# A change to a kernel

A Trainium2 kernel in raw Bass for eight cores. Each change is traced through the code before it is run; then its result is given, and at the end why.

## The inputs

From the reference program:

~~~python
kernel_name = 'mk_seq_postln_d1_jaxref_1024_9d717e'
def setup_inputs(seed: int = 0):
    np.random.seed(seed)
    _w = jnp.asarray
    def _L0_attn_setup():
        import jax, jax.numpy as jnp
        import numpy as np
        import math
        NUM_RFS = 1024
        DIM = 1024
        OUT_DIM = 1024
        B, S = (4, 2048)
        def _rfs(xw, ab, AB, gs):
            dot_products = jnp.einsum('...d,rd->...r', xw, ab[:, None] * gs)
            correction = (0.5 * jnp.sum(xw * xw, axis=-1))[..., None] * (ab * ab)
            return 1.0 / math.sqrt(NUM_RFS) * AB * jnp.exp(dot_products - correction)
        key = jax.random.key(seed)
        k1, k2, k3, k4 = jax.random.split(key, 4)
        x = jax.random.normal(k1, (B, S, DIM), dtype=jnp.float32) * 0.03
        input_weights = jax.random.normal(k2, (OUT_DIM, DIM), dtype=jnp.float32) * 0.03
        xis = jax.random.uniform(k3, (NUM_RFS,), dtype=jnp.float32) * 0.5
        proj_matrix = jax.random.normal(k4, (NUM_RFS, DIM), dtype=jnp.float32)
        return {'x': x, 'input_weights': input_weights, 'xis': xis, 'proj_matrix': proj_matrix}
    _L0_attn_in = _L0_attn_setup()
    def _L0_ffn_setup():
        import jax, jax.numpy as jnp
        import numpy as np
        DIM = 1024
        HIDDEN = 3072
        SCALE = 1.0 / 127.0
        def _dequant(w_int, dtype):
            return w_int.astype(dtype) * jnp.asarray(SCALE, dtype)
        key = jax.random.key(seed)
        k_x, k_g, k_u, k_d = jax.random.split(key, 4)
        x = jax.random.normal(k_x, (4, 2048, DIM), dtype=jnp.float32)
        w_gate = jax.random.randint(k_g, (HIDDEN, DIM), -127, 128, dtype=jnp.int32)
        w_up = jax.random.randint(k_u, (HIDDEN, DIM), -127, 128, dtype=jnp.int32)
        w_down = jax.random.randint(k_d, (DIM, HIDDEN), -127, 128, dtype=jnp.int32)
        return {'x': x, 'w_gate': w_gate, 'w_up': w_up, 'w_down': w_down}
    _L0_ffn_in = _L0_ffn_setup()
    _d = {
        "L0_attn_x": _L0_attn_in["x"],
        "L0_attn_input_weights": _L0_attn_in["input_weights"],
        "L0_attn_xis": _L0_attn_in["xis"],
        "L0_attn_proj_matrix": _L0_attn_in["proj_matrix"],
        "L0_ffn_w_gate": _L0_ffn_in["w_gate"],
        "L0_ffn_w_up": _L0_ffn_in["w_up"],
        "L0_ffn_w_down": _L0_ffn_in["w_down"],
    }
    _x0 = _d["L0_attn_x"]
    _d["L0_attn_x"] = jax.random.normal(jax.random.fold_in(jax.random.key(seed), 1), (2, 8192, 1024), dtype=_x0.dtype)
    del _x0
    return _d
~~~

## The kernel

This version passes the check below. Lines that stand in the diff are not repeated here, as marked.

~~~python
import math
import numpy as np
import ml_dtypes
import concourse.bass as bass
import concourse.mybir as mybir
from concourse.bass_utils import run_bass_kernel_spmd
F32 = mybir.dt.float32
BF16 = mybir.dt.bfloat16
I8 = mybir.dt.int8
AF = mybir.ActivationFunctionType
OP = mybir.AluOpType
NCORES = 8
D = 1024
H = 3072
T = 2048
TILE = 512
NT = T // TILE
NM = T // 128
DK = D // 128
RC = D // 128
HC = H // 128
HP = HC // 2
LN32 = math.log(32.0)
KB = 1024
SLOT = 7 * 1024
A_BLOCK = {1: 4, 2: 5, 3: 0, 4: 1, 5: 6, 6: 3, 7: 2}
B_BLOCK = {1: 4, 2: 0, 3: 2, 4: 3, 5: 1, 6: 6, 7: 5}
SBUF0 = 16512
ENGINES = ("sync", "gpsimd", "vector", "scalar", "tensor")
class Prog:
    def __init__(self, nc):
        self.nc = nc
        self.q = {e: [] for e in ENGINES}
        self.sem = {}
        self.count = {}
        self.waited = {}
    def counter(self, name):
        if name not in self.sem:
            self.sem[name] = self.nc.alloc_semaphore(name)
            self.count[name] = 0
        return self.sem[name]
    def wait(self, eng, *tokens):
        for tok in tokens:
            if tok is None:
                continue
            name, val = tok
            if self.waited.get((eng, name), 0) >= val:
                continue
            self.waited[eng, name] = val
            self.q[eng].append(lambda e, h=self.sem[name], v=val: e.wait_ge(h, v))
    def run(self, eng, fn, *tokens):
        self.wait(eng, *tokens)
        self.q[eng].append(fn)
    def mark(self, eng, fn, *tokens, by=1, name=None):
        self.wait(eng, *tokens)
        name = name or "s_" + eng
        h = self.counter(name)
        self.count[name] += by
        self.q[eng].append(lambda e: fn(e).then_inc(h, by))
        return name, self.count[name]
    def dma(self, eng, name, dst, src, *tokens):
        return self.mark(eng, lambda e: e.dma_start(dst, src), *tokens, by=16, name=name)
def build_nc():
    nc = bass.Bass("TRN2", target_bir_lowering=False)
    xfm_h = nc.dram_tensor("xfm", [128, NT * 4096], F32, kind="ExternalInput")
    xtok_h = nc.dram_tensor("xtok", [T, D], F32, kind="ExternalInput")
    projT_h = nc.dram_tensor("projT", [128, 8192], F32, kind="ExternalInput")
    iwT_h = nc.dram_tensor("iwT", [128, 8192], F32, kind="ExternalInput")
    wgu_h = nc.dram_tensor("wgu", [128, HC * 2048], I8, kind="ExternalInput")
    wd_h = nc.dram_tensor("wd", [128, HC * 1024], I8, kind="ExternalInput")
    t_hbm = nc.dram_tensor("t_hbm", [128, 7, 6144], BF16, kind="Internal")
    x1_hbm = nc.dram_tensor("x1_hbm", [T, D], BF16, kind="Internal")
    xisc_h = nc.dram_tensor("xisc", [128, DK], F32, kind="ExternalInput")
    out_h = nc.dram_tensor("out", [T, D], F32, kind="ExternalOutput")
    p = Prog(nc)
    def at(name, kb, cols, dt):
# ... lines 77 to 83 stand in the diff
    lnst2 = at("lnst2", 1.375, 8 * 16, F32)
    proj = at("proj", 2, 8192, BF16)
    iw = at("iw", 18, 8192, BF16)
    xf = at("xf", 34, NT * 4096, BF16)
# ... lines 88 to 101 stand in the diff
    hact = at("hact", 58, HC * 2048, BF16)
# ... lines 103 to 108 stand in the diff
    xres = at("xres", 190, 8 * 1024, BF16)
    junk2 = at("junk2", 206, 512, BF16)
    P = nc.alloc_psum_tensor("P", [128, 8 * 512], F32)
    def bank(b, n=1):
        return P[:, b * 512:(b + n) * 512]
# ... lines 114 to 120 stand in the diff
    ld_x, ld_pj, ld_iw = {}, {}, {}
    def load_x(t, k):
        o = t * 4096 + k * 1024
        ld_x[t, k] = load(f"ld_x{t}{k}", xf[:, o:o + 1024], xfm_h[:, o:o + 1024])
    def load_pj(g, k):
        o = g * 4096 + k * 1024
        ld_pj[g, k] = load(f"ld_pj{g}{k}", proj[:, o:o + 1024], projT_h[:, o:o + 1024])
    for k in range(4):
        load_x(0, k)
        load_pj(0, k)
    t_ident = p.mark("gpsimd", lambda e: e.affine_select(
        ident[:, :], identsrc[:, :], [[-1, 128]], OP.is_equal, 0.0, base=0, channel_multiplier=1), t_src)
    for k in range(4):
# ... lines 134 to 171 stand in the diff
        s = n % 2
        ld_ring[n] = load(f"ld_ring{s}", ring[:, s * SLOT:s * SLOT + 4096],
                          wgu_h[:, ORDER[n] * 4096:(ORDER[n] + 1) * 4096], *tokens)
    def ring_sums(n, w):
        w_sum[n, w] = sums(lambda i: slot_block(n % 2, i, w * 512, w * 512 + 512), (ld_ring[n],), ["gpsimd"] * 5)
    ld_xt = {}
# ... lines 178 to 235 stand in the diff
    t_exp = {}
    def evict_exp(ps, sb, t_s, rc, width, out, t_mm):
        s = arg_n[0] % 2
        arg_n[0] += 1
        a = arg[:, s * 1024:s * 1024 + width]
        t_arg = p.mark("vector", lambda e: e.scalar_tensor_tensor(
            a, sb, xisc[:, rc:rc + 1], ps, OP.mult, OP.add), t_mm, t_s, t_xis, arg_used.get(s))
        t_out = p.mark("scalar", lambda e: e.activation(
            out, a, AF.Exp, bias=biasx[:, rc:rc + 1], scale=xisc[:, rc:rc + 1]), t_arg, t_bias)
        arg_used[s] = t_out
        return t_arg, t_out
    def feat_mm(rc, dk, t, b, g):
        lhsT = proj[:, g * 4096 + dk * 512 + (rc % 4) * 128:g * 4096 + dk * 512 + (rc % 4) * 128 + 128]
        rhs = xf[:, t * 4096 + dk * 512:t * 4096 + (dk + 1) * 512]
        fn = lambda e: e.matmul(bank(b), lhsT, rhs, start=(dk == 0), stop=(dk == DK - 1))
        w = (ld_x[t, dk // 2], ld_pj[g, dk // 2], freed[b] if dk == 0 else None)
        if dk == DK - 1:
            return p.mark("tensor", fn, *w)
        p.run("tensor", fn, *w)
        return None
    def feat_unit(t, g, mid=None):
        b0 = 4 * (unit[0] % 2)
        unit[0] += 1
        toks = {}
        for dk in range(DK):
            if dk == 6 and mid is not None:
                mid((b0 + 7) % 8)
            for j in range(4):
                toks[j] = feat_mm(4 * g + j, dk, t, b0 + j, g)
        return b0, toks
    def feat_evict(t, g, b0, toks):
        for j in range(4):
            rc = 4 * g + j
            o = (t % 2) * 512
            freed[b0 + j], t_exp[t, rc] = evict_exp(
                bank(b0 + j), sbc[:, o:o + 512], s_ready[t], rc, 512,
                fe[:, t * 4096 + rc * 512:t * 4096 + (rc + 1) * 512], toks[j])
            sbc_used[t] = freed[b0 + j]
    t_wexp = {}
    def w_mm(rc, dk, oh, b):
        lhsT = proj[:, (rc // 4) * 4096 + dk * 512 + (rc % 4) * 128:(rc // 4) * 4096 + dk * 512 + (rc % 4) * 128 + 128]
        rhs = iw[:, dk * 1024 + oh * 512:dk * 1024 + (oh + 1) * 512]
        fn = lambda e: e.matmul(bank(b), lhsT, rhs, start=(dk == 0), stop=(dk == DK - 1))
        w = (ld_iw[dk // 2], freed[b] if dk == 0 else None)
        if dk == DK - 1:
            return p.mark("tensor", fn, *w)
        p.run("tensor", fn, *w)
        return None
    def w_unit(n, mid=None):
        b0 = 4 * (unit[0] % 2)
        unit[0] += 1
        toks = {}
        for dk in range(DK):
            for j in range(2):
                for oh in range(2):
                    toks[j] = w_mm(2 * n + j, dk, oh, b0 + 2 * j + oh)
        if mid is not None:
            mid((b0 + 4) % 8 + 2)
        return b0, toks
    sw_ready = [None]
    def w_evict(n, b0, toks):
        for j in range(2):
            rc = 2 * n + j
# ... lines 299 to 342 stand in the diff
    feat_evict(3, 1, *u)
    t_mm1 = ("s_tensor", p.count["s_tensor"])
    ln_done = {}
    def ln_stats(n, z, t_z):
        c = 8 * (n % 8)
        col = lambda j: lnst[:, c + j:c + j + 1]
        t_m = p.mark("vector", lambda e: e.tensor_scalar_mul(col(1), col(0), -1.0 / D), t_z)
        t_m2 = p.mark("vector", lambda e: e.scalar_tensor_tensor(
            col(2), col(1), -1.0, col(1), OP.mult, OP.mult), t_m)
        t_v = p.mark("vector", lambda e: e.tensor_scalar_add(col(3), col(2), 1e-5), t_m2)
        t_s = p.mark("scalar", lambda e: e.activation(junk[:, :], z, AF.Square, accum_out=col(4)), t_z)
        t_l = p.mark("scalar", lambda e: e.activation(
            col(5), col(4), AF.Ln, bias=col(3), scale=1.0 / D), t_v, t_s)
        t_r = p.mark("scalar", lambda e: e.activation(col(6), col(5), AF.Exp, scale=-0.5), t_l)
        return col(1), col(6), t_r
    def attn_mm(i, oh, rc, b):
        t, m = divmod(i, 4)
        lhsT = fe[:, t * 4096 + rc * 512 + m * 128:t * 4096 + rc * 512 + (m + 1) * 128]
        rhs = wt[:, rc * 1024 + oh * 512:rc * 1024 + (oh + 1) * 512]
        fn = lambda e: e.matmul(bank(b), lhsT, rhs, start=(rc == 0), stop=(rc == RC - 1))
        w = (t_exp[t, rc], t_wexp[rc], freed[b] if rc == 0 else None)
        if rc == RC - 1 and oh == 1:
            return p.mark("tensor", fn, *w)
# ... lines 366 to 373 stand in the diff
        s = i % 3
        z = z1[:, s * 1024:(s + 1) * 1024]
        xt = xtok[:, (i % 4) * 1024:(i % 4 + 1) * 1024]
        c = 8 * (i % 8)
        t_z = p.mark("vector", lambda e: e.scalar_tensor_tensor(
            z, bank(b0, 2), 1.0, xt, OP.mult, OP.add, accum_out=lnst[:, c:c + 1]),
            tok, ld_xt[i], ln1.get(i - 3))
        freed[b0] = freed[b0 + 1] = t_z
        z1_read[i] = t_z
# ... lines 383 to 388 stand in the diff
        st_x1[i] = p.dma("sync", f"st_x1{i % 4}", x1_hbm[i * 128:(i + 1) * 128, :], x1k[:, o:o + 1024], ln1[i])
    t_x1t, turned, st_x1 = {}, {}, {}
    def turn(i, b):
        t, m = divmod(i, 4)
        pt = bank(b).bitcast(BF16)
        for dk in range(DK):
            fn = lambda e, dk=dk: e.transpose(
                pt[:, dk * 128:(dk + 1) * 128], x1k[:, (i % 4) * 1024 + dk * 128:(i % 4) * 1024 + (dk + 1) * 128], ident[:, :])
            if dk == DK - 1:
                tok = p.mark("tensor", fn)
            else:
                p.run("tensor", fn, ln1[i], t_ident, freed[b] if dk == 0 else None)
        turned[i] = tok
        dst = x1t[:, t * 4096:(t + 1) * 4096].rearrange("p (dk n) -> p dk n", dk=DK)[:, :, m * 128:(m + 1) * 128]
        src = pt.rearrange("p (dk n) -> p dk n", dk=DK)
        t_x1t[i] = freed[b] = p.mark("scalar", lambda e: e.activation(dst, src, AF.Copy), tok, t_mm1)
    x_op = {}
    def x_block(pr, i):
        if i < 4:
            row, col = ((0, 0), (1, 1), (0, 1), (1, 0))[i]
            o = (2 * pr + col) * 4096 + row * 2048
# ... lines 410 to 426 stand in the diff
    def hslot(s, half, tile):
        o = s * 4096 + half * 2048 + tile * 512
        return hact[:, o:o + 512]
    def product(k, n, pr, w, b, start, stop, *tokens):
        i, j = A_BLOCK[k], B_BLOCK[k]
        for dk in range(4):
            lhsT = slot_block(n % 2, i, w * 512 + dk * 128, w * 512 + (dk + 1) * 128)
            rhs = x_block(pr, j)[:, dk * 512:(dk + 1) * 512]
            fn = lambda e, dk=dk, lhsT=lhsT, rhs=rhs: e.matmul(
                bank(b), lhsT, rhs, start=(start and dk == 0), stop=(stop and dk == 3),
                skip_group_check=not start)
            if dk == 3:
                return p.mark("tensor", fn)
            p.run("tensor", fn, *w_sum[n, w][i], *x_op[pr][j], *tokens)
    def gate_up(u, n, pr, w):
        s = ORDER[n]
        bB, bC, bA, bZ = range(4 * w, 4 * w + 4)
        sc = 1.0 if w == 0 else 1.0 / 16129.0
        par = w * 2 + u % 2
        eb = ebuf[:, par * 512:(par + 1) * 512]
        wb = wbuf[:, par * 512:(par + 1) * 512]
        t4 = product(4, n, pr, w, bB, True, True, freed[bB])
        c4 = p.mark("scalar", lambda e: e.activation(eb, bank(bB), AF.Copy, scale=sc), t4, eb_free.get(par))
        t5 = product(5, n, pr, w, bC, True, True, freed[bC])
        e1 = p.mark("vector", lambda e: e.scalar_tensor_tensor(eb, bank(bC), -sc, eb, OP.mult, OP.add), t5, c4)
        t1 = product(1, n, pr, w, bA, True, True, freed[bA])
        e2 = p.mark("vector", lambda e: e.scalar_tensor_tensor(eb, bank(bA), sc, eb, OP.mult, OP.add), t1, e1)
        t6 = product(6, n, pr, w, bZ, True, True, freed[bZ])
        w1 = p.mark("vector", lambda e: e.scalar_tensor_tensor(
            wb, bank(bZ), sc, eb, OP.mult, OP.add), t6, e2, wb_free.get(par))
        freed[bZ] = w1
        t2 = product(2, n, pr, w, bB, False, True, c4)
        t3 = product(3, n, pr, w, bC, False, True, e1)
        t7 = product(7, n, pr, w, bA, True, True, e2)
        unit_pe[u] = t7
        h = {(i, j): hslot(s, i, 2 * pr + j) for i in range(2) for j in range(2)}
        late = (ln1[NM - 1],) + (tuple(st_x1[i] for i in range(NM - 4, NM)) + (turned[NM - 1],) if s == 0 else ())
        if w == 0:
            def silu(i, j, src, *tokens):
                return p.mark("scalar", lambda e: e.activation(h[i, j], src, AF.Silu, scale=1.0 / 127.0), *tokens)
            g21 = silu(1, 0, bank(bB), t2, *late)
            w2 = p.mark("vector", lambda e: e.scalar_tensor_tensor(wb, bank(bC), sc, wb, OP.mult, OP.add), t3, w1)
            g12 = silu(0, 1, bank(bC), t3, w2)
            w3 = p.mark("vector", lambda e: e.scalar_tensor_tensor(
                wb, bank(bB), -sc, wb, OP.mult, OP.add), t2, g21, w2)
            e3 = p.mark("vector", lambda e: e.scalar_tensor_tensor(eb, bank(bA), sc, eb, OP.mult, OP.add), t7, w1)
            wb_free[par] = silu(1, 1, wb, w3)
            eb_free[par] = silu(0, 0, eb, e3)
            freed[bB], freed[bC], freed[bA] = w3, g12, e3
            t_h[u] = eb_free[par]
            return
        sg = t_h[u]
        def mult(i, j, b, *tokens):
            return p.mark("vector", lambda e: e.scalar_tensor_tensor(
                h[i, j], bank(b), sc, h[i, j], OP.mult, OP.mult), sg, *tokens)
        h21 = mult(1, 0, bB, t2)
        w2 = p.mark("vector", lambda e: e.scalar_tensor_tensor(wb, bank(bC), sc, wb, OP.mult, OP.add), t3, w1)
        w3 = p.mark("vector", lambda e: e.scalar_tensor_tensor(wb, bank(bB), -sc, wb, OP.mult, OP.add), t2, w2)
        h12 = mult(0, 1, bC, t3)
        e3 = p.mark("vector", lambda e: e.scalar_tensor_tensor(eb, bank(bA), sc, eb, OP.mult, OP.add), t7, w1)
        wb_free[par] = p.mark("gpsimd", lambda e: e.tensor_tensor(h[1, 1], wb, h[1, 1], OP.mult), w3, sg)
        eb_free[par] = p.mark("gpsimd", lambda e: e.tensor_tensor(h[0, 0], eb, h[0, 0], OP.mult), e3, sg)
        freed[bB], freed[bC], freed[bA] = w3, h12, e3
        t_h[u] = (e3, eb_free[par])
    units = [(0, 0), (1, 0), (0, 1), (1, 1)] + [(n, pr) for n in range(2, HP) for pr in range(2)]
    for u, (n, pr) in enumerate(units):
# ... lines 493 to 506 stand in the diff
    def load_t(i):
# ... lines 508 to 515 stand in the diff
        o = ((1 - row) * 4096 if row else 0) + m * 1024
        o = row * 4096 + m * 1024
# ... lines 518 to 524 stand in the diff
        load_xr(0, 1, m)
    load_t(0)
    load_t(1)
    for m in range(4):
        load_xr(0, 0, m)
    load_t(2)
    s_op = {}
    s_used = {}
    def h_block(pr, i):
        row, col = ((0, 0), (1, 1), (0, 1), (1, 0))[i]
        return hact[:, :].rearrange("p (s h t n) -> p s h t n", s=HP, h=2, t=4)[:, :, col, 2 * pr + row, :]
    def s_sum(pr, o):
        i, j, op = {6: (0, 2, OP.add), 4: (0, 1, OP.add), 5: (3, 1, OP.add),
                    3: (3, 0, OP.subtract), 2: (2, 1, OP.subtract)}[o]
        if o < 4:
            dst = h_block(pr, o)
            behind = s_op[pr, {3: 5, 2: 6}[o]]
        else:
            b = o % 2 if o != 4 else 1
            b = {6: 0, 4: 1, 5: 0}[o]
            dst = sbuf[b][:, :].rearrange("p (s n) -> p s n", s=HP)
            behind = s_used.get(b) or unit_pe[last]
        a, c = h_block(pr, i), h_block(pr, j)
        s_op[pr, o] = p.mark("vector", lambda e: e.tensor_tensor(dst, a, c, op), behind, *h_done[pr])
    h_done = {0: t_h[last - 1], 1: t_h[last]}
    def s_view(pr, o):
        if o < 4:
            return h_block(pr, o)
        return sbuf[{6: 0, 4: 1, 5: 0}[o]][:, :].rearrange("p (s n) -> p s n", s=HP)
    def zq(row, col, m):
        o = m * 2048 + row * 1024 + col * 512
        return zd[:, o:o + 512]
    st_out = {}
    part = {}
    def lcol(row, m, j):
        c = 16 * (4 * row + m) + j
        return lnst2[:, c:c + 1]
    junk_used = [None]
    def square_half(row, col, m, tok):
        junk_used[0] = p.mark("scalar", lambda e: e.activation(
            junk2[:, :], zq(row, col, m), AF.Square, accum_out=lcol(row, m, 2 + col)), tok, junk_used[0])
        return junk_used[0]
    def norm_out(pr, row, m, t_a, t_early, early, late):
        col = lambda j: lcol(row, m, j)
        t_e = p.mark("vector", lambda e: e.tensor_scalar(
            col(4), col(2 + early), 1.0 / D, 1e-5, OP.mult, OP.add), t_early)
        t_q = square_half(row, late, m, t_a)
        t_m = p.mark("vector", lambda e: e.tensor_scalar(col(5), col(0), col(1), 1.0 / D, OP.add, OP.mult), t_a)
        t_n = p.mark("vector", lambda e: e.tensor_scalar(col(6), col(0), col(1), -1.0 / D, OP.add, OP.mult), t_a)
        t_v = p.mark("vector", lambda e: e.scalar_tensor_tensor(
            col(7), col(6), col(5), col(4), OP.mult, OP.add), t_n, t_e)
        t_l = p.mark("scalar", lambda e: e.activation(
            col(8), col(2 + late), AF.Ln, bias=col(7), scale=1.0 / D), t_v, t_q)
        t_r = p.mark("scalar", lambda e: e.activation(col(9), col(8), AF.Exp, scale=-0.5), t_l)
        z = zd[:, m * 2048 + row * 1024:m * 2048 + (row + 1) * 1024]
        t_o = p.mark("vector", lambda e: e.tensor_scalar(z, z, col(6), col(9), OP.add, OP.mult), t_r)
        i = 8 * pr + 4 * row + m
        st_out[pr, row, m] = p.dma("sync", f"st{row}{m}", out_h[i * 128:(i + 1) * 128, :], z, t_o)
    def add(out, b, sc, other, acc, *tokens):
        if acc is None:
            return p.mark("vector", lambda e: e.scalar_tensor_tensor(
                out, bank(b), sc, other, OP.mult, OP.add), *tokens)
        return p.mark("vector", lambda e: e.scalar_tensor_tensor(
            out, bank(b), sc, other, OP.mult, OP.add, accum_out=acc), *tokens)
    def pool(out, a, c, op, *tokens):
        return p.mark("gpsimd", lambda e: e.tensor_tensor(out, a, c, op), *tokens)
    zt = {}
    def down_evict(pr, k, m, b, tok):
        z11, z12, z21, z22 = zq(0, 0, m), zq(0, 1, m), zq(1, 0, m), zq(1, 1, m)
        x0, x1 = xr(0, m), xr(1, m)
        if k == 4:
            zt[m] = {21: add(z21, b, 1.0, x1[:, 0:512], None, tok, ld_xr[pr, 1, m], st_out.get((pr - 1, 1, m)))}
            freed[b] = zt[m][21]
            return
        q = zt[m]
        if k == 5:
            q[12] = add(z12, b, 1.0, x0[:, 512:1024], None, tok, ld_xr[pr, 0, m], st_out.get((pr - 1, 0, m)))
            q[11] = add(z11, b, -1.0, z21, None, q[21])
            freed[b] = q[11]
        elif k == 1:
            q[11] = freed[b] = add(z11, b, 1.0, z11, None, tok, q[11])
        elif k == 3:
            q[12] = freed[b] = add(z12, b, 1.0, z12, lcol(0, m, 1), tok, q[12])
            q["q12"] = square_half(0, 1, m, q[12])
            q[22] = pool(z22, z11, z12, OP.add, q[11], q[12])
            t = pool(z11, z11, x0[:, 0:512], OP.add, q[22])
            q[11] = pool(z11, z11, x1[:, 0:512], OP.subtract, t)
            t = pool(z22, z22, x0[:, 512:1024], OP.subtract, q[22])
            q[22] = xr_done[pr, m] = pool(z22, z22, x1[:, 512:1024], OP.add, t)
        elif k == 7:
            q[11] = freed[b] = add(z11, b, 1.0, z11, lcol(0, m, 0), tok, q[11])
            norm_out(pr, 0, m, q[11], q["q12"], 1, 0)
        elif k == 2:
            q[21] = freed[b] = add(z21, b, 1.0, z21, lcol(1, m, 0), tok, q[21])
            q["q21"] = square_half(1, 0, m, q[21])
            q[22] = pool(z22, z22, z21, OP.subtract, q[22], q[21])
        else:
            q[22] = freed[b] = add(z22, b, 1.0, z22, lcol(1, m, 1), tok, q[22])
            norm_out(pr, 1, m, q[22], q["q21"], 0, 1)
    def down(i):
        pr, k = i // 7, SEQ[i % 7]
        o = A_BLOCK[k]
        ready = s_op[pr, o] if o > 1 else None
        view = s_view(pr, o)
        t_b = tbuf[i % 3]
        for m in range(4):
            b = (4 * i + m) % 8
            for s in range(HP):
                lhsT = view[:, s, m * 128:(m + 1) * 128]
                rhs = t_b[:, s * 512:(s + 1) * 512]
                fn = lambda e, lhsT=lhsT, rhs=rhs, s=s, b=b: e.matmul(
                    bank(b), lhsT, rhs, start=(s == 0), stop=(s == HP - 1))
                if s == HP - 1:
                    tok = p.mark("tensor", fn)
                elif s == 0:
                    p.run("tensor", fn, ld_t[i], ready, *h_done[pr], freed[b])
                else:
                    p.run("tensor", fn)
            down_evict(pr, k, m, b, tok)
        t_pe[i] = tok
        if o in (6, 4, 5):
            s_used[{6: 0, 4: 1, 5: 0}[o]] = tok
        if i + 3 < 14:
            load_t(i + 3)
    s_sum(0, 6)
    for i in range(14):
        pr, k = i // 7, SEQ[i % 7]
        down(i)
        if k == 4:
            s_sum(pr, 4)
        elif k == 5:
            s_sum(pr, 2)
        elif k == 1:
            s_sum(pr, 5)
        elif k == 3:
            s_sum(pr, 3)
        elif k == 2 and pr == 0:
            s_sum(1, 6)
            for m in range(4):
                load_xr(1, 1, m)
                load_xr(1, 0, m)
    p.wait("sync", *st_out.values())
    with nc.Block() as block:
        @block.sync
        def _(e):
            for f in p.q["sync"]:
                f(e)
        @block.gpsimd
        def _(e):
            for f in p.q["gpsimd"]:
                f(e)
        @block.vector
        def _(e):
            for f in p.q["vector"]:
                f(e)
        @block.scalar
        def _(e):
            for f in p.q["scalar"]:
                f(e)
        @block.tensor
        def _(e):
            for f in p.q["tensor"]:
                f(e)
    return nc
_NC_CACHE = None
def _get_nc():
    global _NC_CACHE
    if _NC_CACHE is None:
        _NC_CACHE = build_nc()
    return _NC_CACHE
def kernel(L0_attn_x, L0_attn_input_weights, L0_attn_xis, L0_attn_proj_matrix,
           L0_ffn_w_gate, L0_ffn_w_up, L0_ffn_w_down):
    x = np.asarray(L0_attn_x, dtype=np.float32)
    iw = np.asarray(L0_attn_input_weights, dtype=np.float32)
    xis = np.asarray(L0_attn_xis, dtype=np.float32)
    proj = np.asarray(L0_attn_proj_matrix, dtype=np.float32)
    wg = np.asarray(L0_ffn_w_gate, dtype=np.int32)
    wu = np.asarray(L0_ffn_w_up, dtype=np.int32)
    wd = np.asarray(L0_ffn_w_down, dtype=np.int32)
    def pack(mT, nchunk):
        f = mT.shape[1]
        return np.ascontiguousarray(
            mT.reshape(nchunk, 128, f).transpose(1, 0, 2).reshape(128, nchunk * f))
    xr = x.reshape(16384, D)
    xfmT = xr.T
    projT = np.ascontiguousarray(
        proj.T.reshape(DK, 128, 2, 512).transpose(1, 2, 0, 3).reshape(128, 8192))
    iwT = pack(np.ascontiguousarray(iw.T), DK)
    quads = ((0, 0), (1, 1), (0, 1), (1, 0))
# ... lines 714 to 722 stand in the diff
        xfc = xfmT[:, c * T:(c + 1) * T].reshape(DK, 128, NT, TILE)
        xfc = np.ascontiguousarray(
            xfc.transpose(1, 2, 0, 3).reshape(128, NT * 4096))
        in_maps.append(dict(
            xfm=xfc, xtok=np.ascontiguousarray(xr[c * T:(c + 1) * T]),
            projT=projT, iwT=iwT, wgu=wgu, wd=wdT, xisc=xisc))
    nc = _get_nc()
    res = run_bass_kernel_spmd(nc, in_maps, core_ids=list(range(NCORES)))
    out = np.concatenate([res.results[c]["out"] for c in range(NCORES)], axis=0)
    return out.reshape(2, 8192, D)
~~~

## The check

Each version is built for the chip and then run in the instruction-level simulator with its race detector on. The run must end, and the outputs must be finite and agree with the reference within bounds. A version can fail by a data race, a semaphore race, a deadlock, NaN or inf, wrong values, a read of memory that it has not written, or a refusal by the build. The simulator fills memory that was never written with NaN and refuses most reads of bytes that still belong to an earlier tile.

## Change 1, to the kernel above

~~~diff
--- before.py
+++ after.py
@@ -77,7 +77,7 @@
         return nc.alloc_sbuf_tensor_at(name, [128, cols], dt, offset=SBUF0 + int(kb * KB))
     ident = at("ident", 0, 128, BF16)
     identsrc = at("identsrc", 0.25, 128, BF16)
-    ones32 = at("ones32", 0.5, 128, F32)
+    mhalf = at("mhalf", 0.5, 128, BF16)
     xisc = at("xisc_sb", 1, DK, F32)
     biasx = at("biasx", 1.0625, DK, F32)
     lnst = at("lnst", 1.125, 8 * 8, F32)
@@ -88,14 +88,13 @@
     wt = at("wt", 66, 8192, BF16)
     fe = at("fe", 82, NT * 4096, BF16)
     xtok = at("xtok_sb", 114, 4 * 1024, F32)
-    sqw = at("sqw", 114, 7 * 1024, F32)
+    sqw = at("sqw", 114, 8192, BF16)
     z1 = at("z1", 130, 3 * 1024, F32)
-    sbc = at("sbc", 142, 2 * 512, F32)
+    sqx = at("sqx", 130, 2 * 4096, BF16)
     swbc = at("swbc", 146, 1024, F32)
-    sq = at("sq", 182, 2 * 1024, F32)
-    acc = at("acc", 190, 1024, F32)
-    arg = at("arg", 194, 2 * 1024, F32)
-    junk = at("junk", 202, 1024, BF16)
+    sbc = at("sbc", 150, 2 * 512, F32)
+    arg = at("arg", 182, 2 * 1024, F32)
+    junk = at("junk", 196, 1024, BF16)
     x1k = at("x1k", 58, 4 * 1024, BF16)
     x1t = at("x1t", 2, NT * 4096, BF16)
     xsum = at("xsum", 34, 2 * 3 * 2048, BF16)
@@ -103,6 +102,7 @@
     ring = at("ring", 154, 2 * SLOT, BF16)
     ebuf = at("ebuf", 182, 4 * 512, F32)
     wbuf = at("wbuf", 190, 4 * 512, F32)
+    stage5 = at("stage5", 198, 7 * 512, BF16)
     zd = at("zd", 2, 8 * 1024, F32)
     tbuf = [at(f"tbuf{i}", kb, 6144, BF16) for i, kb in enumerate((154, 34, 178))]
     sbuf = [at(f"sbuf{i}", kb, 6144, BF16) for i, kb in enumerate((46, 166))]
@@ -114,7 +114,7 @@
     freed = {b: None for b in range(8)}
     t_xis = p.dma("sync", "ld_xis", xisc[:, :], xisc_h[:, :])
     t_src = p.mark("vector", lambda e: e.memset(identsrc[:, :], 1.0))
-    t_ones = p.mark("vector", lambda e: e.memset(ones32[:, :], 1.0))
+    t_half = p.mark("vector", lambda e: e.memset(mhalf[:, :], -0.5))
     t_bias = p.mark("vector", lambda e: e.tensor_scalar_add(biasx[:, :], xisc[:, :], -LN32), t_xis)
     def load(name, dst, src, *tokens):
         return p.dma("gpsimd", name, dst, src, *tokens)
@@ -134,38 +134,40 @@
         load_pj(1, k)
     def sums(view, toks, plan):
         out = {0: toks, 1: toks}
-        todo = ((6, 0, 2, OP.add), (4, 0, 1, OP.add), (3, 3, 0, OP.subtract), (5, 3, 1, OP.add), (2, 2, 1, OP.subtract))
-        todo = [todo[i] for i in (0, 1, 3, 2, 4)]
-        for (o, i, j, op), eng in zip(todo, plan):
-            behind = {3: out.get(5), 2: out.get(6)}.get(o, ())
-            out[o] = (p.mark(eng, lambda e, o=o, i=i, j=j, op=op: e.tensor_tensor(
-                view(o), view(i), view(j), op), *toks, *behind),)
+        for o, eng in zip((6, 4, 5, 3, 2), plan):
+            one_sum(out, o, view, toks, eng)
         return out
+    def one_sum(out, o, view, toks, eng):
+        i, j, op = {6: (0, 2, OP.add), 4: (0, 1, OP.add), 5: (3, 1, OP.add),
+                    3: (3, 0, OP.subtract), 2: (2, 1, OP.subtract)}[o]
+        behind = {3: out.get(5), 2: out.get(6)}.get(o, ())
+        out[o] = (p.mark(eng, lambda e: e.tensor_tensor(view(o), view(i), view(j), op), *toks, *behind),)
     def slot_block(s, i, lo=0, hi=1024):
         return ring[:, s * SLOT + i * 1024 + lo:s * SLOT + i * 1024 + hi]
-    ld_stage, st_stage = {}, {}
-    def stage_load(c):
-        s = c % 2
-        ld_stage[c] = load(f"ld_stage{s}", ring[:, s * SLOT:s * SLOT + 4096],
-                           wd_h[:, c * 4096:(c + 1) * 4096], st_stage.get(c - 2))
-    def stage_sums(c):
-        s = c % 2
-        done = sums(lambda i: slot_block(s, i), (ld_stage[c],), ["gpsimd"] * 5)
-        st_stage[c] = p.dma(
-            "gpsimd", f"st_stage{s}", t_hbm[:, :, c * 1024:(c + 1) * 1024],
-            ring[:, s * SLOT:(s + 1) * SLOT].rearrange("p (k n) -> p k n", k=7), *[done[o][0] for o in (6, 4, 5, 3, 2)])
+    ld_stage, st_stage, stage_done = {}, {}, {}
+    def stage_block(s, i, n=1):
+        if s < 6:
+            o = (s % 4) * 3584 + i * 512
+            return ring[:, o:o + n * 512]
+        return stage5[:, i * 512:(i + n) * 512]
+    def stage_load(s):
+        b = s % 4 if s < 6 else 4
+        free = st_stage.get(s - 4 if s < 6 else s - 1 if s > 6 else None)
+        ld_stage[s] = load(f"ld_stage{b}", stage_block(s, 0, 4), wd_h[:, s * 2048:(s + 1) * 2048], free)
+    def stage_sums(s):
+        done = sums(lambda i: stage_block(s, i), (ld_stage[s],), ["gpsimd"] * 5)
+        stage_done[s] = [done[o][0] for o in (6, 4, 5, 3, 2)]
+    def stage_store(s):
+        b = s % 4 if s < 6 else 4
+        st_stage[s] = p.dma("sync", f"st_stage{b}", t_hbm[:, :, s * 512:(s + 1) * 512],
+                            stage_block(s, 0, 7).rearrange("p (k n) -> p k n", k=7), *stage_done[s])
     for t in (1, 2, 3):
         for k in range(4):
             load_x(t, k)
-        if t < 3:
-            stage_load(t - 1)
     for k in range(4):
         ld_iw[k] = load(f"ld_iw{k}", iw[:, k * 2048:(k + 1) * 2048], iwT_h[:, k * 2048:(k + 1) * 2048])
-    stage_sums(0)
-    stage_sums(1)
-    for c in (2, 3):
-        stage_load(c)
-        stage_sums(c)
+    for s in range(4):
+        stage_load(s)
     ORDER = list(range(1, HP)) + [0]
     ld_ring, w_sum = {}, {}
     def load_ring(n, *tokens):
@@ -178,58 +180,36 @@
     z1_read = {}
     def load_xt(i):
         s = i % 4
-        first = (ld_iw[3], t_accw) if i < 4 else ()
+        first = (ld_iw[3], sw_mm[0]) if i < 4 else ()
         ld_xt[i] = p.dma("sync", f"ld_xt{s}", xtok[:, s * 1024:(s + 1) * 1024],
                          xtok_h[i * 128:(i + 1) * 128, :], *first, z1_read.get(i - 4))
-    sq_used = {}
-    sq_n = [0]
-    acc_done = [None]
-    def square_sum(t):
-        last = None
-        for k in range(4):
-            n = sq_n[0]
-            sq_n[0] += 1
-            s = n % 2
-            if k == 0:
-                buf = acc[:, :]
-                busy = acc_done[0]
+    s_ready, sbc_used = {}, {}
+    sq_read = {}
+    t_sq = {}
+    def norm_x(t):
+        o = (t % 2) * 4096
+        for k in range(2):
+            a, b = k * 2048, (k + 1) * 2048
+            t_sq[t, k] = p.mark("vector", lambda e, a=a, b=b: e.tensor_tensor(
+                sqx[:, o + a:o + b], xf[:, t * 4096 + a:t * 4096 + b], xf[:, t * 4096 + a:t * 4096 + b], OP.mult),
+                ld_x[t, 2 * k], ld_x[t, 2 * k + 1], sq_read.get(t - 2))
+    def norm_x_mm(t, b):
+        o = (t % 2) * 4096
+        for dk in range(DK):
+            fn = lambda e, dk=dk: e.matmul(
+                bank(b), mhalf[:, :], sqx[:, o + dk * 512:o + (dk + 1) * 512], start=(dk == 0), stop=(dk == DK - 1))
+            if dk < DK - 1:
+                p.run("tensor", fn, t_sq[t, dk // 4], t_half, freed[b])
             else:
-                buf = sq[:, s * 1024:(s + 1) * 1024]
-                busy = sq_used.get(s)
-            o = t * 4096 + k * 1024
-            t_sq = p.mark("scalar", lambda e, buf=buf, o=o: e.activation(
-                buf, xf[:, o:o + 1024], AF.Square), ld_x[t, k], busy)
-            if k == 0:
-                last = t_sq
-            else:
-                last = p.mark("vector", lambda e, buf=buf: e.tensor_tensor(
-                    acc[:, :], acc[:, :], buf, OP.add), t_sq, last)
-                sq_used[s] = last
-        return last
-    def square_sum_w():
-        buf = lambda k: swbc[:, :] if k == 0 else sqw[:, (k - 1) * 1024:k * 1024]
-        t_sq = [p.mark("scalar", lambda e, k=k: e.activation(
-            buf(k), iw[:, k * 1024:(k + 1) * 1024], AF.Square), ld_iw[k // 2]) for k in range(8)]
-        lo, hi = t_sq[0], t_sq[4]
-        for k in range(1, 4):
-            lo = p.mark("gpsimd", lambda e, k=k: e.tensor_tensor(buf(0), buf(0), buf(k), OP.add), t_sq[k], lo)
-        for k in range(5, 8):
-            hi = p.mark("vector", lambda e, k=k: e.tensor_tensor(buf(4), buf(4), buf(k), OP.add), t_sq[k], hi)
-        return p.mark("vector", lambda e: e.tensor_tensor(buf(0), buf(0), buf(4), OP.add), lo, hi)
-    s_ready = {}
-    def norm_x(t):
-        t_acc = square_sum(t)
-        return p.mark("vector", lambda e: e.tensor_tensor(
-            acc[:, 0:512], acc[:, 0:512], acc[:, 512:1024], OP.add), t_acc)
-    sbc_used = {}
-    def norm_x_mm(t, t_acc, b):
-        t_mm = p.mark("tensor", lambda e: e.matmul(
-            bank(b), ones32[:, :], acc[:, 0:512], start=True, stop=True), t_acc, t_ones, freed[b])
-        acc_done[0] = t_mm
-        o = (t % 2) * 512
+                sq_read[t] = p.mark("tensor", fn)
+        c = (t % 2) * 512
         s_ready[t] = p.mark("scalar", lambda e: e.activation(
-            sbc[:, o:o + 512], bank(b), AF.Copy, scale=-0.5), t_mm, sbc_used.get(t - 2))
+            sbc[:, c:c + 512], bank(b), AF.Copy), sq_read[t], sbc_used.get(t - 2))
         freed[b] = s_ready[t]
+    def norm_w(k):
+        a, b = k * 2048, (k + 1) * 2048
+        t_sq["w", k] = p.mark("vector", lambda e: e.tensor_tensor(
+            sqw[:, a:b], iw[:, a:b], iw[:, a:b], OP.mult), ld_iw[k])
     unit = [0]
     arg_used = {}
     arg_n = [0]
@@ -299,44 +279,55 @@
             t_arg, t_wexp[rc] = evict_exp(bank(b0 + 2 * j, 2), swbc[:, :], sw_ready[0], rc, 1024,
                                           wt[:, rc * 1024:(rc + 1) * 1024], toks[j])
             freed[b0 + 2 * j] = freed[b0 + 2 * j + 1] = t_arg
-    def norm_w_mm(t_acc):
-        def mid(b):
+    sw_mm = [None]
+    def norm_w_mm(b):
+        for dk in range(DK):
             for h in range(2):
-                t_mm = p.mark("tensor", lambda e, h=h: e.matmul(
-                    bank(b + h), ones32[:, :], swbc[:, h * 512:(h + 1) * 512], start=True, stop=True),
-                    t_acc, freed[b + h])
-            sw_ready[0] = p.mark("scalar", lambda e: e.activation(
-                swbc[:, :], bank(b, 2), AF.Copy, scale=-0.5), t_mm)
-            freed[b] = freed[b + 1] = sw_ready[0]
-        return mid
-    t_acc = norm_x(0)
+                fn = lambda e, dk=dk, h=h: e.matmul(
+                    bank(b + h), mhalf[:, :], sqw[:, dk * 1024 + h * 512:dk * 1024 + (h + 1) * 512],
+                    start=(dk == 0), stop=(dk == DK - 1))
+                if dk < DK - 1 or h == 0:
+                    p.run("tensor", fn, t_sq["w", dk // 2], freed[b + h])
+                else:
+                    sw_mm[0] = p.mark("tensor", fn)
+        sw_ready[0] = p.mark("scalar", lambda e: e.activation(swbc[:, :], bank(b, 2), AF.Copy), sw_mm[0])
+        freed[b] = freed[b + 1] = sw_ready[0]
+    norm_x(0)
     u = feat_unit(0, 0)
-    norm_x_mm(0, t_acc, 7)
+    norm_x_mm(0, 7)
     feat_evict(0, 0, *u)
+    norm_x(1)
     u = feat_unit(0, 1)
     feat_evict(0, 1, *u)
-    t_acc = norm_x(1)
-    u = feat_unit(1, 0, mid=lambda b: norm_x_mm(1, t_acc, b))
+    u = feat_unit(1, 0, mid=lambda b: norm_x_mm(1, b))
+    norm_x(2)
     feat_evict(1, 0, *u)
-    t_acc2 = norm_x(2)
     u = feat_unit(1, 1)
+    norm_x(3)
     feat_evict(1, 1, *u)
-    u = feat_unit(2, 0, mid=lambda b: norm_x_mm(2, t_acc2, b))
+    u = feat_unit(2, 0, mid=lambda b: norm_x_mm(2, b))
     feat_evict(2, 0, *u)
-    t_acc3 = norm_x(3)
+    norm_w(0)
+    norm_w(1)
     u = feat_unit(2, 1)
     feat_evict(2, 1, *u)
-    u = feat_unit(3, 0, mid=lambda b: norm_x_mm(3, t_acc3, b))
-    t_accw = square_sum_w()
+    norm_w(2)
+    norm_w(3)
+    u = feat_unit(3, 0, mid=lambda b: norm_x_mm(3, b))
     feat_evict(3, 0, *u)
     for n in range(4):
-        u = w_unit(n, mid=norm_w_mm(t_accw) if n == 0 else None)
+        u = w_unit(n, mid=norm_w_mm if n == 0 else None)
+        if n == 0:
+            for i in range(4):
+                load_xt(i)
         w_evict(n, *u)
-    for c in (4, 5):
-        stage_load(c)
-        stage_sums(c)
-    for n in range(2):
-        load_ring(n, st_stage[4 + n])
+    for s in range(6):
+        stage_sums(s)
+        stage_store(s)
+        if s < 2:
+            stage_load(s + 4)
+    for n in (1, 0):
+        load_ring(n, *[st_stage[s] for s in ((2, 3) if n == 1 else (4, 5))])
         for w in range(2):
             ring_sums(n, w)
     u = feat_unit(3, 1)
@@ -366,8 +357,8 @@
         p.run("tensor", fn, *w)
         return None
     ln1 = {}
-    def attn(i):
-        b0 = 2 * (i % 3)
+    def attn(i, between=None):
+        b0 = 2 * ((i + 2) % 3)
         for rc in range(RC):
             for oh in range(2):
                 tok = attn_mm(i, oh, rc, b0 + oh)
@@ -383,6 +374,8 @@
         if i + 4 < NM:
             load_xt(i + 4)
         negm, rstd, t_r = ln_stats(i, z, t_z)
+        if between is not None:
+            between()
         o = (i % 4) * 1024
         ln1[i] = p.mark("vector", lambda e: e.tensor_scalar(
             x1k[:, o:o + 1024], z, negm, rstd, OP.add, OP.mult), t_r, t_mm1, turned.get(i - 4), st_x1.get(i - 4))
@@ -410,17 +403,17 @@
             return x1t[:, o:o + 2048]
         o = (pr * 3 + i - 4) * 2048
         return xsum[:, o:o + 2048]
-    def x_sums(pr, plan):
-        toks = tuple(t_x1t[i] for i in range(8 * pr, 8 * pr + 8))
-        x_op[pr] = sums(lambda i: x_block(pr, i), toks + (t_mm1,), plan)
-    for i in range(4):
-        load_xt(i)
+    def x_sum(pr, o):
+        toks = tuple(t_x1t[i] for i in range(8 * pr, 8 * pr + 8)) + (t_mm1,)
+        out = x_op.setdefault(pr, {0: toks, 1: toks})
+        one_sum(out, o, lambda i: x_block(pr, i), toks, "vector")
+    x_todo = [5, 3, 4, 6, 2]
+    def x_sum_next():
+        x_sum(0, x_todo.pop(0))
     for i in range(NM):
-        attn(i)
+        attn(i, x_sum_next if 10 <= i < 15 else None)
         if i >= 2:
             turn(i - 2, 6 + i % 2)
-        if i == 11:
-            x_sums(0, ["gpsimd", "gpsimd", "vector", "vector", "gpsimd"])
     t_h = {}
     eb_free, wb_free = {}, {}
     unit_pe = {}
@@ -493,14 +486,28 @@
         gate_up(u, n, pr, 0)
         if u == 0:
             turn(NM - 2, 6)
+        if u == 1:
+            x_sum(1, 3)
+            x_sum(1, 4)
         gate_up(u, n, pr, 1)
         if u == 0:
             turn(NM - 1, 3)
-            x_sums(1, ["gpsimd", "vector", "vector", "vector", "gpsimd"])
-        if pr == 1 and n + 2 < HP:
-            load_ring(n + 2, unit_pe[u])
-            for w in range(2):
-                ring_sums(n + 2, w)
+            x_sum(1, 5)
+        if u == 1:
+            x_sum(1, 6)
+            x_sum(1, 2)
+        if pr == 1:
+            s = {0: 6, 1: 7, 3: 8, 5: 9, 7: 10, 9: 11}.get(n)
+            if n + 2 < HP:
+                load_ring(n + 2, unit_pe[u])
+            if s is not None:
+                stage_load(s)
+            if n + 2 < HP:
+                for w in range(2):
+                    ring_sums(n + 2, w)
+            if s is not None:
+                stage_sums(s)
+                stage_store(s)
     SEQ = (4, 5, 1, 3, 7, 2, 6)
     last = len(units) - 1
     ld_t, t_pe = {}, {}
@@ -508,8 +515,8 @@
         b = i % 3
         first = {0: (unit_pe[last - 2],), 1: (unit_pe[last - 1],),
                  2: (unit_pe[last], *t_h[last])}.get(i, ())
-        ld_t[i] = p.dma("sync", f"ld_t{b}", tbuf[b][:, :], t_hbm[:, B_BLOCK[SEQ[i % 7]], :],
-                        *first, t_pe.get(i - 3), *[st_stage[c] for c in range(6)])
+        ld_t[i] = p.dma("sync" if i < 3 else "scalar", f"ld_t{b}", tbuf[b][:, :], t_hbm[:, B_BLOCK[SEQ[i % 7]], :],
+                        *first, t_pe.get(i - 3), *st_stage.values())
     ld_xr = {}
     xr_done = {}
     def xr(row, m):
@@ -518,7 +525,7 @@
         return xres[:, o:o + 1024]
     def load_xr(pr, row, m):
         i = 8 * pr + 4 * row + m
-        behind = (ln1[NM - 1],) if row else (unit_pe[last], *t_h[last])
+        behind = (st_stage[11],) if row else (unit_pe[last], *t_h[last])
         ld_xr[pr, row, m] = p.dma("sync", f"ld_xr{row}{m}", xr(row, m), x1_hbm[i * 128:(i + 1) * 128, :],
                                   st_x1[i], *(behind if pr == 0 else (xr_done[0, m],)))
     for m in range(4):
@@ -714,9 +721,9 @@
     gu = np.stack([wg.astype(np.int8), wu.astype(np.int8)]).reshape(2, 2, HP, 128, 2, 4, 128)
     gu = np.stack([gu[:, i, :, :, j] for i, j in quads])
     wgu = np.ascontiguousarray(gu.transpose(5, 2, 0, 1, 4, 3).reshape(128, HC * 2048))
-    wdq = wd.T.astype(np.int8).reshape(2, 6, 2, 128, 2, 512)
-    wdq = np.stack([wdq[i, :, :, :, j] for i, j in quads])
-    wdT = np.ascontiguousarray(wdq.transpose(3, 1, 0, 2, 4).reshape(128, HC * 1024))
+    wdq = wd.T.astype(np.int8).reshape(2, HP, 128, 2, 512)
+    wdq = np.stack([wdq[i, :, :, j] for i, j in quads])
+    wdT = np.ascontiguousarray(wdq.transpose(2, 1, 0, 3).reshape(128, HC * 1024))
     xisc = np.ascontiguousarray(xis.reshape(DK, 128).T)
     in_maps = []
     for c in range(NCORES):
~~~

### Trace

1. The hunks in diff order, without judgement.
 - Allocations: `mhalf` replaces `ones32` at 0.5; `sqw` becomes bf16 at 114–130; new `sqx` at 130–146; `sbc` moves to 150–154, `arg` to 182–190, `junk` to 196–198; `sq` and `acc` go; new `stage5` at 198–205 (KB).
 - Memset: `mhalf` is -0.5 on vector.
 - Sums and staging: `one_sum` is split out; 12 stages of 512 columns replace 6 of 1024. Stages 0–5 use ring quarters, 6–11 use `stage5`; semaphores `ld_stage0..4`, `st_stage0..4`; stores move to sync.
 - Norms: squares go to bf16 on vector and the sum runs over eight accumulating matmuls. `load_xt` waits on `sw_mm[0]`.
 - Schedule: norms are interleaved, `load_xt(0..3)` comes earlier, the ring is loaded in order 1, 0.
 - `attn`: `b0 = 2 * ((i + 2) % 3)`, plus a `between` hook.
 - `x_sum`: one sum at a time on vector.
 - Unit loop: stages 6–11 run beside ring loads.
 - `load_t` goes on the scalar queue from i = 3; `load_xr` row 1 waits `st_stage[11]`.
 - Host: `wd` is packed in 12 chunks.

2. Address map. `sqx` has 8192 bf16 columns, 16 KB, 130–146, so it ends where `swbc` (146–150) starts. `sbc` is 150–154 and `ring` is 154–182. `arg` 182–190 lies on `ebuf`, `junk` 196–198 on the last `wbuf` quarter, and `stage5` 198–205 on `xres` row 1. `hact` 58–154 covers `sqw`, `sqx`, `swbc` and `sbc`. Each overlap needs an ordering, taken below.

3. Can `xtok` loads overwrite `sqw` before PE has read it? `first = (ld_iw[3], sw_mm[0])` is read at the call. The calls come after `w_unit(0, mid=norm_w_mm)`, and mid has run by then, so `sw_mm[0]` is the mark of dk = 7, h = 1. The Trainium skill states that matmuls complete in program order, so all sixteen reads are covered. Closed.

4. Can `z1` overwrite `sqx`? The first `z1` write waits `tok` of attn(0), a later tensor mark than every `norm_x_mm`. Within `sqx`, norm_x(2) waits `sq_read.get(0)` and norm_x(3) waits `sq_read.get(1)`. Both were set earlier: the first by `norm_x_mm(0, 7)`, the second in the mid of feat_unit(1, 0). Closed.

5. `arg` against `ebuf`: the first `ebuf` write is `c4`, after `t4`. PE passed `t_exp[3, rc]` in attention before `t4`, and those tokens mark the last `arg` reads. `junk` against `wbuf` par 3 (u = 1, w = 1): `w1` follows `e2`, `e1`, `c4`, and `c4` counts on `s_scalar` after attn(15)'s Square. Both are ordered.

6. Are the norm values right? `mhalf` is memset and waited on through `t_half`. Out[p, n] is the sum over dk and partitions of -0.5·x², which is what scale -0.5 gave. Index check: half k covers columns k·2048 on, so dk 0–3 are k = 0, matching `t_sq[t, dk // 4]`; for iw, 2048 columns are two dk of 1024, matching `dk // 2`. Loads: half k needs `ld_x[t, 2k]` and `[t, 2k+1]`, both waited.
 Rounding each square to bf16 costs about 0.03 on a sum near 512, multiplied by xis² ≤ 0.25. That is no more than what the bf16 rounding of x already costs. The operands are bf16 SBUF into fp32 PSUM, and legal.

7. PSUM banks. norm_x_mm(0) uses bank 7, first use, then freed by `s_ready[0]`. Mids for t = 1, 2, 3 run in units 2, 4, 6 with b0 = 0, so bank 7 again; its last owner was unit 1, 3 or 5, whose `feat_evict` was emitted before and set `freed[7]`. `norm_w_mm` runs in unit 7, b0 = 4, so b = (4+4)%8+2 = 2, banks 2 and 3; `feat_evict(3, 0)` freed them. w_unit(1) on banks 0–3 then waits `sw_ready`. Accumulation groups open at dk = 6 lie in banks 0–3, not in 7.
 `attn`: i = 0 uses 4, 5; i = 1 uses 0, 1; i = 2 uses 2, 3; i = 15 uses 4, 5. Each first matmul waits `freed`, and turns stay on 6 and 7. Closed.

8. Staging slots. Stage s < 6 starts at (s%4)·3584, so stages 0, 1 (and 4, 5) fill ring slot 0 and 2, 3 fill slot 1. `load_ring(1)` waits stores 2 and 3; `load_ring(0)` waits stores 4 and 5, which themselves follow 0 and 1. Stage 4's load waits `st_stage[0]`. For s = 6 the key is `None`, so no wait and a fresh buffer; s = 7 waits `st_stage[6]`, and so on to 11.
 Could two DMAs share `st_stage0` in flight? Store 4 waits sums of load 4, which waited store 0. The values 16 then 32 are strictly ordered; `st_stage4` climbs to 96 serially in the same way. `ld_stage` is the same.

9. Sum order. Stages use 6, 4, 5, 3, 2, with 3 behind 5 and 2 behind 6. `x_todo` is 5, 3, 4, 6, 2 for i = 10..14, five pops; `t_x1t[7]` exists from turn(7) at i = 9. For pr = 1: 5 at u = 0 after turn(15), then 3, 4, 6, 2 at u = 1, before u = 2 first uses pr = 1. `out.get(5)` is therefore never `None` when o = 3, nor `out.get(6)` when o = 2. The xsum writes land on `xf`, whose PE readers end at `t_mm1`; the vector's own reads of `xf` fed matmuls before that mark. Closed.

10. iw is now read by vector, and x1t overwrites it through scalar in `turn`. The turn waits transposes that waited `ln1[0]`, a vector mark after norm_w, and also `t_mm1`. Ordered.

11. `stage5` and `xres` row 1. Does dropping `ln1[NM - 1]` expose anything? Row 1 is 198–206; `arg` and `junk` have left it, and `stage5` is its only earlier tenant. Its last reader is store 11, n = 9, waited as `st_stage[11]`. Its writers, gpsimd sums and loads, precede that store. Row 0 (`wbuf`, `junk`) still waits `t_h[last]`. The x1_hbm read waits `st_x1[i]`.

12. `load_t` reads t_hbm after all twelve stores, with waits emitted separately for sync and scalar since `waited` is keyed by engine. `ld_t0` is incremented from sync (i = 0), then from scalar (i = 3). Could both meet one wait? Load 3 waits `t_pe[0]`, and PE had waited the full 16 first, so increments do not mix. A bf16 copy from the scalar queue is a plain HWDGE transfer; the casting wd loads stay on gpsimd, where the Trainium skill says casts must go.

13. Hang. Every wait names a token already marked when it is emitted, and each queue runs in emission order, so emission order is a valid schedule. The scalar `load_t(i + 3)` waits only `t_pe[i]`, whose producers precede it. No cycle forms.

14. Host packing. wd.T reshaped (2, 12, 128, 2, 512), stacked to (4, 12, 128, 512), transposed to (128, 12, 4, 512): chunk s is four blocks of 512 in quad order, as `stage_block(s, 0, 4)` expects. The store at `s * 512` matches `t_b[:, s * 512:...]` in `down`, and 12·512 = 6144.

15. Weighing. No fault was found. The riskiest new access is the `load_xr` row 1 write over `stage5`, closed by `behind = (st_stage[11],) if row`; next is the `ld_t` semaphore shared by two queues, closed by `t_pe.get(i - 3)`. The forecast is a pass.

Verdict before the run: it passes the check (chance of passing: 88 in 100).

### Result

The version passed the check. It also gave the right result on a Trainium2 chip.

## Why change 1 passed

A near version failed with a data race:

~~~text
RaceCondition: Single-core race (core 0)
READ(sqx_58) without proper synchronization with prior op WRITE(sqx_58) which is DVE instruction #16, but this READ is only synchronized with DVE instructions through #15.
Prior Instruction I-880 : DVE TensorTensor out=[dt.bfloat16@sqx_58_set:[[8192, 128], [1, 2048]]] in=[dt.bfloat16@xf_52_set+8192:[[16384, 128], [1, 2048]], dt.bfloat16@xf_52_set+8192:[[16384, 128], [1, 2048]]] op=AluOpType.mult  update:S[s_vector]++1
[cut]
~~~

From that version to this one:

~~~diff
--- before.py
+++ after.py
@@ -146,5 +146,4 @@
         return ring[:, s * SLOT + i * 1024 + lo:s * SLOT + i * 1024 + hi]
     ld_stage, st_stage, stage_done = {}, {}, {}
-    stage_buf = {}
     def stage_block(s, i, n=1):
         if s < 6:
@@ -204,7 +203,7 @@
             else:
                 sq_read[t] = p.mark("tensor", fn)
-        o = (t % 2) * 512
+        c = (t % 2) * 512
         s_ready[t] = p.mark("scalar", lambda e: e.activation(
-            sbc[:, o:o + 512], bank(b), AF.Copy), sq_read[t], sbc_used.get(t - 2))
+            sbc[:, c:c + 512], bank(b), AF.Copy), sq_read[t], sbc_used.get(t - 2))
         freed[b] = s_ready[t]
     def norm_w(k):
~~~

The fragile place is `o` in `norm_x_mm`. `Prog` only queues lambdas; they run inside `nc.Block()`, after the builder functions have returned. Such a lambda binds `dk=dk` as a default but looks `o` up when it runs. The code therefore decides the case: `o` must still be `(t % 2) * 4096` at the end of the function. The line `c = (t % 2) * 512` keeps it so by giving the `sbc` offset its own name.

The near version reassigned `o = (t % 2) * 512` there. For t = 1 the eight matmuls then read `sqx` columns 512 to 4607 instead of 4096 to 8191. The message fits: I-880 reads `xf_52_set+8192`, so it is `norm_x(2)` with k = 0, writing columns 0 to 2047. Counting vector marks, 3 precede `norm_x(0)`, which takes 4 and 5; `feat_evict(0, 0)` takes 6 to 9, `norm_x(1)` 10 and 11, `feat_evict(0, 1)` 12 to 15, so this write is 16. The t = 1 matmuls wait for `freed[7]`, which is 15. The message does not print the read, but it is likely one of dk 0 to 2 of t = 1. In the passing version that write covers the half that t = 1 does not read, and `sq_read.get(t - 2)` orders it after t = 0's reads.

The trace in hindsight. The forecast was right. Steps 4 and 7 decided it, with `sq_read.get` and `freed[7]` ordering the `sqx` halves and bank 7. Neither they nor step 6 asked when the queued lambdas read `o`, so the real risk was only partly closed.

Step 13 is false: "waits only `t_pe[i]`". The call in `load_t` also passes `*st_stage.values()`, and `waited` is keyed by engine, so the first scalar load, i = 3, also queues the waits on the stage stores. They were all emitted earlier, so no cycle follows. Step 7's "turns stay on 6 and 7" holds only for the attention loop: `turn(NM - 1, 3)` uses bank 3, behind `freed[3]`. Step 2 says that each overlap's ordering is taken below, but no step takes `hact` over `swbc` and `sbc`.

The passing run settles the `stage5` and shared `ld_t` doubts for the checker. The chip run gave the right result once.

To carry over. When builder functions queue lambdas that run after they return, check that no local the lambda reads, such as an offset, is reassigned later in the same function; bind it as a default or use another name.
